# A change to a kernel

A Trainium2 kernel in raw Bass. Each change is traced through the code before it is run; then its result is given, and at the end why.

## The inputs

From the reference program:

~~~python
kernel_name = 'mk_cond_resid_d4_seqx_r8_154bd7'
~~~

The reference program's inputs, by name, type and shape:

~~~text
x: float32 [128, 32, 256]
itok_B_0_7: int32 [128]
itok_B_1_198: int32 [128]
itok_Bx257_0_4111: int32 [128, 257]
itok_B_37_3939: int32 [128]
itok_B_0_6: int32 [128]
L0_cond_weights: float32 [8, 32, 32]
L1_cond_weights: float32 [200, 32, 32]
L2_cond_Wq: float32 [256, 256]
L2_cond_Wk: float32 [128, 256]
L2_cond_Wv: float32 [128, 256]
L2_cond_Wo: float32 [256, 256]
L2_cond_q_norm_scale: float32 [32]
L2_cond_k_norm_scale: float32 [32]
L2_cond_k_blocks: float32 [4112, 4, 16, 32]
L2_cond_v_blocks: float32 [4112, 4, 16, 32]
L3_cond_W: float32 [256, 256]
L3_cond_A: float32 [8, 16, 256]
L3_cond_Bm: float32 [8, 256, 16]
L3_cond_scalings: float32 [8]
~~~

## The kernel

This version passes the check below. Parts that the changes do not touch are left out, as marked.

~~~python
from contextlib import ExitStack
import numpy as np
import concourse.bass as bass
from concourse import mybir
ALU = mybir.AluOpType
ACT = mybir.ActivationFunctionType
F32 = mybir.dt.float32
BF16 = mybir.dt.bfloat16
I32 = mybir.dt.int32
AX_X = mybir.AxisListType.X
P = 128
SEQS = 128
ROWS = 32
FEAT = 256
TILES = 32
PAIRS = TILES // 2
SPT = 4
HEADS, KVH, HD = 8, 4, 32
BLOCK = 16
BLKW = KVH * BLOCK * HD
NBLOCKS = 16 * 257
SLOTS = 257
WINDOW = 128
WB = 11
WS = 12
SPG = 8
GROUPS = SEQS // SPG
GR = SPG * WS
KEYS = WB * BLOCK
HALF = KEYS // 2
ENT = 3 * SEQS
FIRST_ENT = WINDOW // BLOCK
SKIP = 65536
ADAPTERS, RANK = 8, 16
UNITS = 12
UNITS_AT = ((0, 1), (2, 3), (4, 5), (6, 7), (8,), (9,), (10,), (11,))
NEG = -1.0e30
EPS = 1e-6
MAGIC = 12582912.0
TWO_PI = 6.283185307179586
PI2_HI = 6.28125
PI2_MID = float(np.float32(round((TWO_PI - PI2_HI) * 2**21) / 2**21))
PI2_LO = TWO_PI - PI2_HI - PI2_MID
class Chain:
    def __init__(self, engine, sem):
        self.engine, self.sem, self.base, self.n = engine, sem, 0, 0
    def mark(self, instruction):
        instruction.then_inc(self.sem, 1)
        self.n += 1
    def wait(self):
        self.engine.wait_ge(self.sem, self.base + self.n)
    def link(self, instruction):
        self.mark(instruction)
        self.wait()
    def start(self, base):
        self.base, self.n = base, 0
def spread(ap, axis, n):
    ap = ap.unsqueeze(axis)
    shape = list(ap.shape)
    shape[axis] = n
    return ap.broadcast_to(shape)
def drop(ap):
    return ap.rearrange("p o n -> p (o n)")
def wait_from(engine, sem, value):
    if isinstance(value, int) and value <= 0:
        return
    engine.wait_ge(sem, value)
def build(nc, x, subj, cond, table, lens, adapt, w0, w1, wq, wk, wv, wo, qns, kns, kblk, vblk,
          w3, la, lb, lsc, out):
    with ExitStack() as ctx:
        ctx.enter_context(nc.allow_non_contiguous_dma(reason="index columns and adapter factors"))
        def sb(name, shape, dt=F32):
            return ctx.enter_context(nc.sbuf_tensor(name, shape, dt))
        def sem(name):
            return ctx.enter_context(nc.semaphore(name))
        def dram(name, shape, dt=F32):
            return nc.dram_tensor(name, shape, dt).ap()
        d_mix = dram("mix_scratch", [2, SEQS, ROWS * ROWS])
        d_ent = dram("entry_scratch", [SEQS, 3])
        d_win = dram("window_scratch", [2, SEQS, WS], I32)
        d_row = dram("row_scratch", [SEQS, ROWS], I32)
        d_new = dram("new_scratch", [ENT * BLOCK, 2 * KVH * HD])
        xres = sb("xres", [P, TILES, FEAT])
        qtres = sb("qtres", [P, TILES, 256])
        block_in = sb("block_in", [P, 2, 2 * BLKW])
        blk_raw = block_in[:].rearrange("p a (k n) -> p a k n", k=2)
        turned = block_in[:, 1]
        r1 = sb("window", [P, 2 * 1536 + 1536 + 2 * 2048])
        region = r1[:, 0:2 * 4096].rearrange("p (a n) -> p a n", a=2)
        rp = sb("rope", [P, TILES * 4 * HD])
        rope = rp[:].rearrange("p (t w d) -> p t w d", w=4, d=HD)
        ident = sb("ident", [P, P])
        wqkvT = sb("wqkvT", [P, 2, 512])
        woT = sb("woT", [P, 2, 256])
        w3T = sb("w3T", [P, 2, 256])
        laT = sb("laT", [P, 2, P])
        lbT = sb("lbT", [P, 256])
        mixw = sb("mixw", [P, 2, TILES, ROWS])
        bdmask = sb("bdmask", [P, SPT, ROWS])
        maskA = sb("maskA", [96, SEQS, ROWS], BF16)
        maskB = sb("maskB", [96, BLOCK, WB], BF16)
        mask4 = sb("mask4", [96, 2, SPT, P], BF16)
        admask = sb("admask", [P, SEQS])
        rowidx = sb("rowidx", [P, TILES], I32)
        winidx = sb("winidx", [GR, 2, GROUPS], I32)
        rowcol = sb("rowcol", [P, 2], I32)
        wincol = sb("wincol", [GR, 2], I32)
        kT = r1[:, 0:2 * 1536].rearrange("p (u o r) -> p u o r", u=2, r=GR)
        vT = r1[:, 3072:3072 + SPG * KEYS].rearrange("p (b k) -> p b k", b=SPG)
        vnat = r1[:, 4608:4608 + 4096].rearrange("p (u n) -> p u n", u=2)
        q1 = qtres[:].rearrange("p a n -> p (a n)")
        used = [0]
        def tmp(n, dt=F32):
            a = q1[:, used[0]:used[0] + n]
            used[0] += n
            return a if dt == F32 else a.bitcast(dt)
        eqall = tmp(WB * ENT)
        blk_bc = tmp(ENT)
        e_plus = tmp(ENT)
# ... lines 120 to 185 left out
        qbd = rp[:, 0:2048].rearrange("p (a b c q) -> p a b c q", a=2, b=SPT, c=2)
        prob = rp[:, 2048:2048 + 4 * KEYS].rearrange("p (a c k) -> p a c k", a=2, c=2)
        negm = sb("negm", [P, 2, 2])
        sums = sb("sums", [P, 2, 2])
        rinv = sb("rinv", [P, 2, 2])
        probT = rp[0:HALF, 3072:4096].rearrange("p (a h c q) -> p a h c q", a=2, h=2, c=2)
        e1 = early[:].rearrange("p a b n -> p (a b n)")
        oT = e1[:, 256:512].rearrange("p (c n) -> p c n", c=2)
# ... lines 194 to 197 left out
        ps = [ctx.enter_context(nc.psum_tensor(f"bank{i}", [P, 512], F32)) for i in range(8)]
        psMix, psT, psQKV, psQT = [ps[0], ps[1]], [ps[2], ps[3]], [ps[4], ps[5]], [ps[6], ps[7]]
        psS = [ps[0], ps[1]]
        psP = [ps[2], ps[3]]
        psR = [ps[4], ps[5]]
        psO, psZ = ps[6], ps[7]
        s = {n: sem(n) for n in (
            "ld_mix", "ld_idx", "ld_w", "ld_x", "ld_x_rest", "consts", "maskA", "mix_gather", "mix_store", "mix_load",
            "ent_out", "ent_bc", "win_out", "win_in", "row_out", "row_in", "ent_idx", "angles", "trig",
            "blk_in0", "blk_in1", "blk_re", "blk_st0", "blk_st1", "wt_pe", "wt_ev", "pool_chain", "dve_chain",
            "wbd", "l0", "x1", "l1", "x2", "xcopy", "xt", "xte", "qkv", "square", "sumsq", "root", "norm",
            "swap", "roped", "vcopy", "qt", "qte", "scat0", "scat1", "vrow",
            "raw_v", "raw_k", "patched",
            "scores", "negmax", "expd", "pt", "pte", "pv", "unit", "unite", "qbd", "normed", "oT", "win_idx", "row_idx", "turned", "mask4", "qzero", "masks",
            "wo", "x3", "x3t", "x3te", "xa", "xam", "l3", "y", "out0", "out1")}
        s_scat = [s["scat0"], s["scat1"]]
        s_out = [s["out0"], s["out1"]]
        s_blk_in, s_blk_st = [s["blk_in0"], s["blk_in1"]], [s["blk_st0"], s["blk_st1"]]
        N_IDX, N_W = 11, 19
        X_FIRST = 6
        d_new_blocks = d_new.rearrange("(b s t) n -> s b (t n)", s=3, t=BLOCK)
        d_patched = d_new.rearrange("(e t) n -> e (t n)", t=BLOCK)
        kflat = kblk.rearrange("n g t d -> n (g t d)")
        vflat = vblk.rearrange("n g t d -> n (g t d)")
        def col(v):
            return v.rearrange("(b o) -> b o", o=1)
        def bcast(v, n):
            return v.partition_broadcast(n)
        block = ctx.enter_context(nc.Block())
        @block.sync
        def _(sp):
# ... lines 229 to 243 left out
            for o in range(2):
                for h in range(KVH):
                    sp.dma_start(wqkv_raw[HD * h:HD * h + HD, o, :],
                                 wq[HD * (2 * h + o):HD * (2 * h + o) + HD, :]).then_inc(wl, 16)
                for u in range(2):
                    sp.dma_start(wo_raw[:, o, P * u:P * u + P].rearrange("p (g d) -> p g d", d=HD),
                                 wo[P * o:P * o + P, :].rearrange("o (g u d) -> u o g d", u=2, d=HD)[u]).then_inc(wl, 16)
                sp.dma_start(w3_raw[:, o, :], w3[P * o:P * o + P, :]).then_inc(wl, 16)
                sp.dma_start(lb_raw[:, o, :].rearrange("p (a r) -> p a r", a=ADAPTERS),
# ... lines 253 to 267 left out
            for e in range(3):
                if e == 2:
                    sp.dma_start(xres[:, X_FIRST:TILES, :], x_rows[:, X_FIRST:TILES, :]).then_inc(s["ld_x_rest"], 16)
                sp.wait_ge(s["blk_re"], 2 * e + 2)
                sp.dma_start(d_new_blocks[e], region[:, (e + 1) % 2, :]).then_inc(s_blk_st[(e + 1) % 2], 16)
            sp.wait_ge(s["row_idx"], 1)
            sp.dma_start(d_row, rows_i[:]).then_inc(s["row_out"], 16)
            sp.wait_ge(s["win_idx"], 2)
            sp.dma_start(d_win.rearrange("k b i -> b k i"), win_i[:]).then_inc(s["win_out"], 16)
            sp.wait_ge(s["row_out"], 16)
            sp.dma_start(rowidx[:], d_row.rearrange("(t b) c -> (b c) t", b=SPT)).then_inc(s["row_in"], 16)
            sp.wait_ge(s["win_out"], 16)
            for k in range(2):
                sp.dma_start(winidx[:, k, :], d_win[k].rearrange("(g b) i -> (b i) g", b=SPG)).then_inc(s["win_in"], 16)
            def store(m, par):
                sp.wait_ge(s["y"], m + 1)
                sp.dma_start(out.rearrange("(t b) c f -> t (b c) f", b=SPT)[bass.ds(m, 1)].rearrange("t p f -> p (t f)"),
                             ys[:, par, :]).then_inc(s_out[par], 16)
            with sp.Fori(0, TILES // 2) as i:
                store(i * 2, 0)
                store(i * 2 + 1, 1)
            sp.wait_ge(s_out[0], 16 * TILES // 2)
            sp.wait_ge(s_out[1], 16 * TILES // 2)
        @block.gpsimd
        def _(pool):
            ch = Chain(pool, s["pool_chain"])
            g = nc.gpsimd
            kw = dict(allow_small_or_imprecise_dtypes=True)
            g.iota(rel, pattern=[[1, SLOTS]], base=0, channel_multiplier=0, **kw)
            g.iota(e_plus, pattern=[[1, ENT]], base=1, channel_multiplier=0, **kw)
            g.iota(own[:], pattern=[[1, 3]], base=1, channel_multiplier=3, **kw)
            g.iota(pidx[:, 0:1], pattern=[[0, 1]], base=0, channel_multiplier=1)
            g.iota(kmt[:], pattern=[[-1, ROWS]], base=0, channel_multiplier=1, **kw)
            g.iota(iota8[:], pattern=[[1, ADAPTERS]], base=0, channel_multiplier=0, **kw)
            g.iota(iotat[:], pattern=[[1, ROWS]], base=0, channel_multiplier=0, **kw)
            g.memset(v_upper.rearrange("p (b s) -> p b s", s=3)[:, :, 1:2], 99.0)
            g.memset(v_upper.rearrange("p (b s) -> p b s", s=3)[:, :, 2:3], 0.0)
# ... lines 305 to 307 left out
            for j in range(16):
                g.memset(invf[:, j:j + 1], float(np.float32(1.0) / np.float32(10000.0 ** (j / 16))))
            ch.mark(g.memset(ident[:], 0.0))
            ch.mark(g.memset(bdmask[:], 1.0))
            ch.link(g.memset(maskB[:], 0.0))
            ch.mark(g.affine_select(out=ident[:], in_=ident[:], compare_op=ALU.not_equal, fill=1.0, base=0,
                                    pattern=[[-1, P]], channel_multiplier=1))
            ch.mark(g.affine_select(out=bdmask[:], in_=bdmask[:], compare_op=ALU.is_ge, fill=0.0, base=0,
                                    pattern=[[-ROWS, SPT], [0, ROWS]], channel_multiplier=1))
            ch.link(g.affine_select(out=maskB[0:64], in_=maskB[0:64], compare_op=ALU.is_ge, fill=NEG, base=-1,
                                    pattern=[[1, BLOCK], [BLOCK, WB]], channel_multiplier=-1))
            ch.mark(g.affine_select(out=maskB[0:64], in_=maskB[0:64], compare_op=ALU.is_ge, fill=NEG, base=WINDOW,
                                    pattern=[[-1, BLOCK], [-BLOCK, WB]], channel_multiplier=1))
            ch.link(g.affine_select(out=bdmask[:], in_=bdmask[:], compare_op=ALU.is_ge, fill=0.0, base=ROWS - 1,
                                    pattern=[[ROWS, SPT], [0, ROWS]], channel_multiplier=-1))
            gates_set = g.memset(gates[:], 0.0)
            gates_set.then_inc(s["consts"], 1)
            pool.wait_ge(s["consts"], 1)
            ch.mark(g.iota(negk[64:96, :], pattern=[[0, 1]], base=0, channel_multiplier=-1, **kw))
            ch.link(g.affine_select(out=maskB[64:96], in_=maskB[64:96], compare_op=ALU.not_equal, fill=NEG, base=0,
                                    pattern=[[0, BLOCK], [1, WB]], channel_multiplier=-1))
            g.memset(gates[:], 0.0).then_inc(s["masks"], 1)
            pool.wait_ge(s["ld_mix"], 32)
            for l, w in ((0, w0), (1, w1)):
                g.indirect_dma_start(mix_raw[:, l, :], None, w.rearrange("n c d -> n (c d)"),
                                     bass.IndirectOffsetOnAxis(ap=mixi[:, l:l + 1], axis=0),
                                     bounds_check=w.shape[0] - 1, oob_is_err=False).then_inc(s["mix_gather"], 16)
            pool.wait_ge(s["ent_idx"], 1)
            def entry_gather(e):
                for kv, src in enumerate((kflat, vflat)):
                    g.indirect_dma_start(blk_raw[:, e % 2, kv, :], None, src,
                                         bass.IndirectOffsetOnAxis(ap=enti[:, e:e + 1], axis=0),
                                         bounds_check=NBLOCKS - 1, oob_is_err=False).then_inc(s_blk_in[e % 2], 16)
# ... lines 341 to 343 left out
            def gate():
                ch.wait()
                ch.mark(g.tensor_tensor(gates[0:1, 0:1], gates[0:1, 1:2], gates[0:1, 2:3], ALU.add))
            def mix_weights(n, j):
                wait_from(pool, s["l1"], n - 1)
                g.tensor_tensor(wbd[:, j].rearrange("p l (b d) -> p l b d", b=SPT),
                                spread(mixw[:, :, bass.ds(n, 1), :].rearrange("p l o d -> p l (o d)"), 2, SPT),
                                spread(bdmask[:], 1, 2), ALU.mult).then_inc(s["wbd"], 1)
            def swap(n, j):
                pool.wait_ge(s["norm"], n + 1)
                wait_from(pool,  s["roped"], n - 1)
                src = qn[:, j, :].rearrange("p (h u d) -> p h u d", u=2, d=16)
                dst = rs[:, j, :].rearrange("p (h u d) -> p h u d", u=2, d=16)
                for a, b, w in ((0, 8, 1), (8, 12, 3)):
                    for u in range(2):
                        ins = g.tensor_tensor(dst[:, a:b, u, :], src[:, a:b, 1 - u, :],
                                              spread(drop(rope[:, bass.ds(n, 1), w, 16 * u:16 * u + 16]), 1, b - a), ALU.mult)
                ins.then_inc(s["swap"], 1)
            def scatter(n, j, first):
                if not first:
                    pool.wait_ge(s_scat[j], (n - j) * 8)
                ch.link(g.tensor_copy(rowcol[:, j:j + 1], rowidx[:, bass.ds(n, 1)]))
                pool.wait_ge(s["roped"], n + 1)
                pool.wait_ge(s["vrow"], n + 1)
                gate()
                g.indirect_dma_start(d_new, bass.IndirectOffsetOnAxis(ap=rowcol[:, j:j + 1], axis=0),
                                     stage[:, j, 256:512], None, bounds_check=ENT * BLOCK - 1, oob_is_err=False
                                     ).then_inc(s_scat[j], 16)
            def part2(i, first, weights):
                for j in range(2):
                    swap(i * 2 + j, j)
                if weights:
                    for j in range(2):
                        mix_weights(i * 2 + 6 + j, j)
                if first:
                    pool.wait_ge(s["row_in"], 16)
                    pool.wait_ge(s_blk_st[0], 16)
                    pool.wait_ge(s_blk_st[1], 32)
                for j in range(2):
                    scatter(i * 2 + j, j, first)
# ... lines 384 to 388 left out
            def masks(m, par, first):
                if not first:
                    pool.wait_ge(s["scores"], m * 4 - 4)
                g.tensor_copy(mask4[:, par].rearrange("p b (r t) -> p b r t", r=4),
                              spread(maskA[:, bass.ds(m * SPT, SPT), :], 2, 4)).then_inc(s["mask4"], 1)
            def columns(grp):
                ch.link(g.tensor_copy(wincol[:], winidx[:, :, bass.ds(grp, 1)].rearrange("p k o -> p (k o)")))
                gate()
            def from_cache(grp):
                for kv, src, done in ((1, vflat, s["raw_v"]), (0, kflat, s["raw_k"])):
                    g.indirect_dma_start(blk_raw[0:GR, 0, kv, :], None, src,
                                         bass.IndirectOffsetOnAxis(ap=wincol[:, 0:1], axis=0),
                                         bounds_check=NBLOCKS - 1, oob_is_err=False).then_inc(done, 16)
            def from_patched(grp):
                pool.wait_ge(s["turned"], grp * 2 + 2)
                gate()
                g.indirect_dma_start(turned[0:GR, :], None, d_patched,
                                     bass.IndirectOffsetOnAxis(ap=wincol[:, 1:2], axis=0),
                                     bounds_check=ENT - 1, oob_is_err=False).then_inc(s["patched"], 16)
            def fetch(grp, m=None):
                from_patched(grp)
                if m is not None:
                    masks(m, 0, False)
                pool.wait_ge(s["patched"], grp * 16 + 16)
                gate()
                columns(grp + 1)
                from_cache(grp + 1)
# ... lines 416 to 451 left out
        def _(act):
            a = nc.scalar
            for n, (dst, w) in enumerate(((wqkvT[:, 0, :], 512), (wqkvT[:, 1, :], 512),
# ... lines 455 to 457 left out
                if dst is not None:
                    a.copy(dst, ps[n % 2][:, 0:w]).then_inc(s["wt_ev"], 1)
                else:
                    a.copy(laT[:].rearrange("p c n -> p (c n)"), ps[n % 2][:, 0:256])
                    a.copy(lbT[:], ps[n % 2][:, 256:512]).then_inc(s["wt_ev"], 1)
            act.wait_ge(s["angles"], 1)
            a.activation(sinb, ang, ACT.Sin)
            a.activation(cosb, kq, ACT.Sin, bias=halfpi[:], scale=-1.0).then_inc(s["trig"], 1)
            def entry_out(e):
# ... lines 467 to 470 left out
                if e == 2:
                    act.wait_ge(s_blk_st[1], 16)
                for kv in range(2):
                    a.copy(region[:, (e + 1) % 2, :].rearrange("p (t k g d) -> p k t g d", t=BLOCK, k=2, g=KVH)[:, kv],
                           blk_raw[:, e % 2, kv, :].rearrange("p (g t d) -> p t g d", g=KVH, d=HD)).then_inc(s["blk_re"], 1)
            def xT_out(n, j):
                act.wait_ge(s["xt"], n + 1)
                wait_from(act, s["qkv"], n - 1)
                a.copy(x2T[:, j].rearrange("p c n -> p (c n)"), psT[j][:, 0:256]).then_inc(s["xte"], 1)
            def keep_x(n, j):
                act.wait_ge(s["x2"], n + 1)
                a.copy(xres[:, bass.ds(n, 1), :].rearrange("p t f -> p (t f)"), x2s[:, j, :]).then_inc(s["xcopy"], 1)
            def squares(n, j):
                act.wait_ge(s["qkv"], n + 1)
                wait_from(act, s["sumsq"], n - 1)
                a.activation(sq[:, j, :], psQKV[j][:, 0:384], ACT.Square).then_inc(s["square"], 1)
            def values(n, j):
                wait_from(act, s["vrow"], n - 1)
                a.copy(vnew[:, j, :], psQKV[j][:, 384:512]).then_inc(s["vcopy"], 1)
            def value_rows(n, j, i):
                act.wait_ge(s["vcopy"], n + 1)
                wait_from(act, s_scat[j], i * 16)
                a.copy(stage[:, j, 384:512], vnew[:, j, :]).then_inc(s["vrow"], 1)
            def root(n, j):
                act.wait_ge(s["sumsq"], n + 1)
                wait_from(act, s["norm"], n - 1)
                a.activation(sd[:, j, :], ss[:, j, :], ACT.Sqrt, bias=epsb[:], scale=1.0 / HD).then_inc(s["root"], 1)
            def qT_out(n, j):
                act.wait_ge(s["qt"], n + 1)
                a.copy(qtres[:, bass.ds(n, 1), :].rearrange("p o n -> p (o n)"), psQT[j][:, 0:256]).then_inc(s["qte"], 1)
            def part2(i, s1, s2, s3, s4):
                if s3:
                    for j in range(2):
                        value_rows(i * 2 + j, j, i)
                for j in range(2):
                    if s2:
                        squares(i * 2 + 2 + j, j)
                        values(i * 2 + 2 + j, j)
                if s4:
                    for j in range(2):
                        qT_out(i * 2 - 2 + j, j)
                if s1:
                    for j in range(2):
                        xT_out(i * 2 + 4 + j, j)
                if s2:
                    for j in range(2):
                        root(i * 2 + 2 + j, j)
                if s1:
                    for j in range(2):
                        keep_x(i * 2 + 4 + j, j)
# ... lines 521 to 524 left out
            part2(-1, True, True, False, False)
            part2(0, True, True, True, False)
            with act.Fori(1, PAIRS - 2) as i:
                part2(i, True, True, True, True)
            part2(PAIRS - 2, False, True, True, True)
            part2(PAIRS - 1, False, False, True, True)
            part2(PAIRS, False, False, False, True)
            def unit_out(grp, par, u):
                act.wait_ge(s["unit"], grp * UNITS + (u + 1))
                src = psR[u % 2]
                if u < 4:
                    ins = a.copy(vT[:, :, 4 * u * WB:4 * (u + 1) * WB].rearrange("p b (o i) -> p o b i", i=WB),
                                 src[:, 0:4 * GR].rearrange("p (o b i) -> p o b i", o=4, b=SPG)[:, :, :, 0:WB])
                elif u < 8:
                    if not (isinstance(grp, int) and grp < 2):
                        act.wait_ge(s["scores"], grp * SPG - SPG)
                    ins = a.copy(kT[:, par, 4 * (u - 4):4 * (u - 3), :].rearrange("p o r -> p (o r)"), src[:, 0:4 * GR])
                else:
                    if not (isinstance(grp, int) and grp < 2):
                        act.wait_ge(s["pv"], grp * SPG - SPG)
                    ins = a.copy(vnat[0:HALF, par, 512 * (u - 8):512 * (u - 7)], src[0:HALF, :])
                ins.then_inc(s["unite"], 1)
            def exps(n, b):
                act.wait_ge(s["negmax"], n + 1)
                if not (isinstance(n, int) and n < 2):
                    act.wait_ge(s["pt"], n - 1)
                for c in range(2):
                    ins = a.activation(prob[:, b % 2, c, :], psS[b % 2][:, c * KEYS:(c + 1) * KEYS], ACT.Exp,
                                       bias=negm[:, b % 2, c:c + 1],
                                       accum_out=sums[:, b % 2, c:c + 1])
                ins.then_inc(s["expd"], 1)
            def heads_out(m):
                act.wait_ge(s["pv"], m * 4 + 4)
                wait_from(act, s["wo"], m)
                a.copy(oT.rearrange("p u (b t) -> p b u t", b=SPT),
                       psO[:, 0:256].rearrange("p (b u t) -> p b u t", b=SPT, u=2)).then_inc(s["oT"], 1)
            def x3T_out(m):
                act.wait_ge(s["x3t"], m + 1)
                wait_from(act, s["l3"], m)
                a.copy(x3T.rearrange("p c n -> p (c n)"), psZ[:, 256:512]).then_inc(s["x3te"], 1)
            def group(grp, par, first, last):
                for b in range(SPG):
                    n = grp * SPG + b
                    if not (last and b == SPG - 1):
                        exps(n + 1, b + 1)
# ... lines 570 to 575 left out
                    if b % 4 == 0 and not (first and b == 0):
                        heads_out(t)
            act.wait_ge(s_blk_st[0], 16)
            act.wait_ge(s_blk_st[1], 32)
            for u in range(UNITS):
                unit_out(0, 0, u)
# ... lines 582 to 592 left out
        def _(dve):
# ... lines 594 to 636 left out
            for t in range(2):
                for w, src in ((0, cosb), (1, sinb)):
                    ins = v.tensor_tensor(
                        rope[:, :, 2 * t + w, :].rearrange("p t (u d) -> p t u d", u=2),
                        spread(src, 2, 2),
                        spread(nscale[:, t, w, :].rearrange("p (u d) -> p u d", u=2), 1, TILES), ALU.mult)
            ins.then_inc(s["trig"], 1)
            link(v.scalar_tensor_tensor(out=j8[:], in0=iota8[:], scalar=pf[:, 2:3], in1=sc_bc[:], op0=ALU.is_equal,
                                        op1=ALU.mult, accum_out=pf[:, 3:4]))
            ch.mark(v.tensor_scalar(admask[:], ad_f[:], pf[:, 2:3], pf[:, 3:4], ALU.is_equal, ALU.mult))
            def turn(grp, kv):
                dve.wait_ge(s["raw_v" if kv else "raw_k"], grp * 16 + 16)
                if not (isinstance(grp, int) and grp < 1):
                    dve.wait_ge(s["unit"], grp * UNITS - (8 if kv else 4))
                v.tensor_copy(turned[0:GR, :].rearrange("p (t k g d) -> p k t g d", t=BLOCK, k=2, g=KVH)[:, kv],
                              blk_raw[0:GR, 0, kv, :].rearrange("p (g t d) -> p t g d", g=KVH, d=HD)).then_inc(s["turned"], 1)
            def add1(n, j):
                dve.wait_ge(s["l0"], n + 1)
                wait_from(dve, s["l1"], n - 1)
                v.tensor_tensor(x1s[:, j, :], xres[:, bass.ds(n, 1), :].rearrange("p o f -> p (o f)"),
                                psMix[j][:, 0:256], ALU.add).then_inc(s["x1"], 1)
            def add2(n, j):
                dve.wait_ge(s["l1"], n + 1)
                wait_from(dve, s["xt"], n - 1)
                wait_from(dve, s["xcopy"], n - 1)
                v.tensor_tensor(x2s[:, j, :], x1s[:, j, :], psMix[j][:, 0:256], ALU.add).then_inc(s["x2"], 1)
            def sumsq(n, j):
                dve.wait_ge(s["square"], n + 1)
                wait_from(dve, s["root"], n - 1)
                v.tensor_reduce(ss[:, j, :], sq[:, j, :].rearrange("p (h d) -> p h d", d=HD), axis=AX_X,
                                op=ALU.add).then_inc(s["sumsq"], 1)
            def norm(n, j):
                dve.wait_ge(s["root"], n + 1)
                ch.link(v.reciprocal(ri[:, j, :], sd[:, j, :]))
                wait_from(dve, s["swap"], n - 1)
                v.tensor_tensor(qn[:, j, :].rearrange("p (h d) -> p h d", d=HD),
                                psQKV[j][:, 0:384].rearrange("p (h d) -> p h d", d=HD),
                                spread(ri[:, j, :], 2, HD), ALU.mult
                                ).then_inc(s["norm"], 1)
            def rotate(n, j):
                dve.wait_ge(s["norm"], n + 1)
                for a_, b_, w in ((0, 8, 0), (8, 12, 2)):
                    ch.mark(v.tensor_tensor(rc[:, j, 32 * a_:32 * b_].rearrange("p (h d) -> p h d", d=HD),
                                            qn[:, j, 32 * a_:32 * b_].rearrange("p (h d) -> p h d", d=HD),
                                            spread(drop(rope[:, bass.ds(n, 1), w, :]), 1, b_ - a_), ALU.mult))
            def finish(n, j, i):
                ch.wait()
                dve.wait_ge(s["swap"], n + 1)
                wait_from(dve, s["qt"], n - 1)
                wait_from(dve, s_scat[j], i * 16)
                v.tensor_tensor(stage[:, j, 0:384], rc[:, j, :], rs[:, j, :], ALU.add).then_inc(s["roped"], 1)
            def part2(i, s1, s2, s3):
                if s1:
                    for j in range(2):
                        add1(i * 2 + 4 + j, j)
                if s3:
                    for j in range(2):
                        rotate(i * 2 + j, j)
                if s1:
                    for j in range(2):
                        add2(i * 2 + 4 + j, j)
                if s2:
                    for j in range(2):
                        sumsq(i * 2 + 2 + j, j)
                if s3:
                    for j in range(2):
                        finish(i * 2 + j, j, i)
                if s2:
                    for j in range(2):
                        norm(i * 2 + 2 + j, j)
# ... lines 707 to 745 left out
            T = lambda k: tok[:, k, :]
# ... lines 747 to 789 left out
            def queries(m, par, first):
                if not first:
                    dve.wait_ge(s["scores"], m * 4 - 4)
                for h in range(KVH):
                    ins = v.tensor_copy(
                        qbd[32 * h:32 * h + 32, par, :, h // 2, 64 * (h % 2):64 * (h % 2) + 64].rearrange("p b (u t) -> p b u t", u=2),
                        qtres[32 * h:32 * h + 32, bass.ds(m, 1), :].rearrange("p o (u b t) -> p (o b) u t", u=2, b=SPT))
                    if h < KVH - 1:
                        ch.mark(ins)
                ins.then_inc(s["qbd"], 1)
            def maxes(n, b):
                dve.wait_ge(s["scores"], n + 1)
                v.tensor_reduce(negm[:, b % 2, :], psS[b % 2][:, 0:2 * KEYS].rearrange("p (c k) -> p c k", c=2),
                                axis=AX_X, op=ALU.max, negate=True).then_inc(s["negmax"], 1)
            def probT_out(n, b):
                dve.wait_ge(s["pt"], n + 1)
                if not (isinstance(n, int) and n < 2):
                    dve.wait_ge(s["pv"], n - 1)
                v.tensor_copy(probT[:, b % 2].rearrange("p a c q -> p (a c q)"), psP[b % 2][0:HALF, :]).then_inc(s["pte"], 1)
            def normalise(n, b):
                dve.wait_ge(s["expd"], n + 1)
                ch.link(v.reciprocal(rinv[:, b % 2, :], sums[:, b % 2, :]))
                v.tensor_tensor(prob[:, b % 2], prob[:, b % 2], spread(rinv[:, b % 2, :], 2, KEYS), ALU.mult
                                ).then_inc(s["normed"], 1)
            def add3(m):
                dve.wait_ge(s["wo"], m + 1)
                v.tensor_tensor(x3s, xres[:, bass.ds(m, 1), :].rearrange("p o f -> p (o f)"), psZ[:, 0:256],
                                ALU.add).then_inc(s["x3"], 1)
            def adapt_in(m):
                dve.wait_ge(s["xa"], m + 1)
                v.tensor_tensor(xam.rearrange("p (b t) -> p b t", b=SPT), psZ[:, 0:P].rearrange("p (b t) -> p b t", b=SPT),
                                spread(admask[:, bass.ds(m * SPT, SPT)], 2, ROWS),
                                ALU.mult).then_inc(s["xam"], 1)
            def add4(m, par):
                dve.wait_ge(s["l3"], m + 1)
                if isinstance(m, int) and m < 2:
                    pass
                else:
                    dve.wait_ge(s_out[par], (m - par) * 8)
                v.tensor_tensor(ys[:, par, :], x3s, psZ[:, 256:512], ALU.add).then_inc(s["y"], 1)
            def group(grp, first, last, turns):
                for b in range(SPG):
                    n = grp * SPG + b
                    if not (last and b == SPG - 1):
                        maxes(n + 1, b + 1)
                    k, t = b % 4, grp * 2 + (b // 4 - 1)
                    if k == 0 and not first:
                        add4(t - 1, b // 4)
                    if not (first and b < 4):
                        if k == 1:
                            add3(t)
                        if k == 3:
                            adapt_in(t)
                    if k == 2 and not (last and b > 4):
                        queries(grp * 2 + (b // 4 + 1), (b // 4 + 1) % 2, first and b < 4)
                    if turns and b in (3, 4):
                        turn(grp + 2, 4 - b)
                    if not (last and b == SPG - 1):
                        normalise(n + 1, b + 1)
                    probT_out(n, b)
            dve.wait_ge(s["qte"], TILES)
            dve.wait_ge(s["xcopy"], TILES)
            dve.wait_ge(s["qzero"], 1)
            queries(0, 0, True)
            for kv in (1, 0):
                turn(1, kv)
            maxes(0, 0)
            normalise(0, 0)
            group(0, True, False, True)
            base = ch.base + ch.n
            with dve.Fori(1, GROUPS - 2) as grp:
                ch.start(base + (grp - 1) * 14)
                group(grp, False, False, True)
                assert ch.n == 14
            ch.start(base + 14 * (GROUPS - 3))
            group(GROUPS - 2, False, False, False)
            group(GROUPS - 1, False, True, False)
            add4(TILES - 2, 0)
            add3(TILES - 1)
# ... lines 869 to 871 left out
        def _(pe):
            t_ = nc.tensor
            pe.wait_ge(s["consts"], 1)
            pe.wait_ge(s["ld_w"], 16 * N_W)
# ... lines 876 to 887 left out
            def mix0(n, j):
                pe.wait_ge(s["wbd"], n + 1)
                wait_from(pe, s["x2"], n - 1)
                t_.matmul(psMix[j][:, 0:256], wbd[:, j, 0, :],
                          xres[:, bass.ds(n, 1), :].rearrange("p o f -> p (o f)"), start=True, stop=True).then_inc(s["l0"], 1)
            def mix1(n, j):
                pe.wait_ge(s["x1"], n + 1)
                t_.matmul(psMix[j][:, 0:256], wbd[:, j, 1, :], x1s[:, j, :], start=True, stop=True
                          ).then_inc(s["l1"], 1)
            def xT(n, j):
                pe.wait_ge(s["x2"], n + 1)
                wait_from(pe, s["xte"], n - 1)
                for c in range(2):
                    ins = t_.transpose(psT[j][:, P * c:P * c + P], x2s[:, j, P * c:P * c + P], ident[:])
                ins.then_inc(s["xt"], 1)
            def qkv(n, j):
                pe.wait_ge(s["xte"], n + 1)
                wait_from(pe, s["norm"], n - 1)
                wait_from(pe, s["vcopy"], n - 1)
                for c in range(2):
                    ins = t_.matmul(psQKV[j][:, :], x2T[:, j, c, :], wqkvT[:, c, :], start=(c == 0), stop=(c == 1))
                ins.then_inc(s["qkv"], 1)
            def qT(n, j):
                pe.wait_ge(s["roped"], n + 1)
                wait_from(pe, s["qte"], n - 1)
                for u in range(2):
                    ins = t_.transpose(psQT[j][:, P * u:P * u + P], stage[:, j, P * u:P * u + P], ident[:])
                ins.then_inc(s["qt"], 1)
            def part2(i, s1, s2, s4):
                if s1:
                    for j in range(2):
                        mix0(i * 2 + 4 + j, j)
                if s2:
                    qkv(i * 2 + 2, 0)
                if s4:
                    for j in range(2):
                        qT(i * 2 - 2 + j, j)
                if s1:
                    for j in range(2):
                        mix1(i * 2 + 4 + j, j)
                if s2:
                    qkv(i * 2 + 3, 1)
                if s1:
                    for j in range(2):
                        xT(i * 2 + 4 + j, j)
# ... lines 933 to 937 left out
            part2(1, True, True, True)
            with pe.Fori(2, PAIRS - 2) as i:
                part2(i, True, True, True)
            part2(PAIRS - 2, False, True, True)
            part2(PAIRS - 1, False, False, True)
            part2(PAIRS, False, False, True)
            pe.wait_ge(s["qte"], TILES)
            pe.wait_ge(s["norm"], TILES)
            def unit(grp, u, first):
                if not (first and u < 2):
                    pe.wait_ge(s["unite"], grp * UNITS + (u - 1))
                if u == 0:
                    pe.wait_ge(s["patched"], grp * 16 + 16)
                if u < 8:
                    kv = 1 if u < 4 else 0
                    for o in range(4):
                        off = 4 * (u % 4) + o
                        ins = t_.transpose(psR[u % 2][:, o * GR:(o + 1) * GR], turned[0:GR, P * (2 * off + kv):P * (2 * off + kv) + P],
                                           ident[0:GR, 0:GR])
                else:
                    if u == 8:
                        pe.wait_ge(s["unite"], grp * UNITS + 4)
                    for k in range(2):
                        b = 2 * (u - 8) + k
                        for h in range(2):
                            ins = t_.transpose(psR[u % 2][0:HALF, P * (2 * k + h):P * (2 * k + h) + P],
                                               vT[:, b, HALF * h:HALF * h + HALF], ident[:])
                ins.then_inc(s["unit"], 1)
            def scores(n, b, par, grp, m):
                if not (isinstance(n, int) and n < 2):
                    pe.wait_ge(s["expd"], n - 1)
                if b % 4 == 0:
                    pe.wait_ge(s["qbd"], m + 1)
                    pe.wait_ge(s["mask4"], m + 1)
                if b == 0:
                    pe.wait_ge(s["unite"], grp * UNITS + 8)
                both = psS[b % 2][:, 0:2 * KEYS].rearrange("p (c k) -> p c k", c=2)
                t_.matmul(both, mask4[:, (b // 4) % 2, b % 4, :], spread(maskB[:].rearrange("p o i -> p (o i)"), 1, 2),
                          start=True, stop=True, skip_group_check=True)
                for c in range(2):
                    ins = t_.matmul(psS[b % 2][:, c * KEYS:(c + 1) * KEYS], qbd[:, (b // 4) % 2, b % 4, c, :],
                                    kT[:, par, :, WS * b:WS * b + WB],
                                    start=False, stop=True, skip_group_check=True)
                ins.then_inc(s["scores"], 1)
            def probs_T(n, b):
                pe.wait_ge(s["normed"], n + 1)
                if not (isinstance(n, int) and n < 2):
                    pe.wait_ge(s["pte"], n - 1)
                for h in range(2):
                    for c in range(2):
                        ins = t_.transpose(psP[b % 2][0:HALF, 256 * h + P * c:256 * h + P * c + P],
                                           prob[:, b % 2, c, HALF * h:HALF * h + HALF], ident[:])
                ins.then_inc(s["pt"], 1)
            def values(n, b, par, grp, m):
                pe.wait_ge(s["pte"], n + 1)
                if b == 0:
                    pe.wait_ge(s["unite"], grp * UNITS + UNITS)
                if b % 4 == 0:
                    wait_from(pe, s["oT"], m)
                for h in range(2):
                    for g_ in range(KVH):
                        ins = t_.matmul(psO[HD * g_:HD * g_ + HD, 64 * (b % 4):64 * (b % 4) + 64],
                                        vnat[0:HALF, par, 256 * b + P * h + HD * g_:256 * b + P * h + HD * g_ + HD],
                                        probT[:, b % 2, h, g_ // 2, 64 * (g_ % 2):64 * (g_ % 2) + 64],
                                        start=(h == 0), stop=(h == 1), skip_group_check=True)
                ins.then_inc(s["pv"], 1)
            def project(m):
                pe.wait_ge(s["oT"], m + 1)
                wait_from(pe, s["y"], m)
                for c in range(2):
                    ins = t_.matmul(psZ[:, 0:256], oT[:, c, :], woT[:, c, :], start=(c == 0), stop=(c == 1))
                ins.then_inc(s["wo"], 1)
            def x3_T(m):
                pe.wait_ge(s["x3"], m + 1)
                wait_from(pe, s["y"], m)
                for c in range(2):
                    ins = t_.transpose(psZ[:, 256 + P * c:256 + P * c + P], x3s[:, P * c:P * c + P], ident[:])
                ins.then_inc(s["x3t"], 1)
            def adapter(m):
                pe.wait_ge(s["x3te"], m + 1)
                for c in range(2):
                    ins = t_.matmul(psZ[:, 0:P], laT[:, c, :], x3T[:, c, :], start=(c == 0), stop=(c == 1))
                ins.then_inc(s["xa"], 1)
            def last(m):
                pe.wait_ge(s["xam"], m + 1)
                for c in range(2):
                    t_.matmul(psZ[:, 256:512], x3T[:, c, :], w3T[:, c, :], start=(c == 0), stop=False)
                t_.matmul(psZ[:, 256:512], xam, lbT[:], start=False, stop=True).then_inc(s["l3"], 1)
            def group(grp, par, first, final):
                for b in range(SPG):
# ... lines 1028 to 1060 left out
_INS = ("x", "itok_B_0_7", "itok_B_1_198", "itok_Bx257_0_4111", "itok_B_37_3939", "itok_B_0_6",
# ... lines 1062 to 1064 left out
def kernel(**inputs):
# ... lines 1066 to 1071 left out
    for name in _INS:
        a = _np.ascontiguousarray(inputs[name])
        arrays[f"in_{name}"] = a
        args.append(nc.dram_tensor(f"in_{name}", a.shape, _mybir.dt.from_np(a.dtype), kind="ExternalInput").ap())
    out = nc.dram_tensor("out", (SEQS, ROWS, FEAT), _mybir.dt.float32, kind="ExternalOutput").ap()
# ... lines 1077 to 1080 left out
~~~

## The check

Each version is built for the chip and then run in the instruction-level simulator with its race detector on. The run must end, and the outputs must be finite and agree with the reference within bounds. A version can fail by a data race, a semaphore race, a deadlock, NaN or inf, wrong values, a read of memory that it has not written, or a refusal by the build. The simulator fills memory that was never written with NaN and refuses most reads of bytes that still belong to an earlier tile.

## Change 1, to the kernel above

~~~diff
--- before.py
+++ after.py
@@ -32,8 +32,8 @@
 FIRST_ENT = WINDOW // BLOCK
 SKIP = 65536
 ADAPTERS, RANK = 8, 16
-UNITS = 12
-UNITS_AT = ((0, 1), (2, 3), (4, 5), (6, 7), (8,), (9,), (10,), (11,))
+UNITS = 4
+UNITS_AT = ((), (), (0, 1), (2, 3), (), (), (), ())
 NEG = -1.0e30
 EPS = 1e-6
 MAGIC = 12582912.0
@@ -98,16 +98,15 @@
         mixw = sb("mixw", [P, 2, TILES, ROWS])
         bdmask = sb("bdmask", [P, SPT, ROWS])
         maskA = sb("maskA", [96, SEQS, ROWS], BF16)
-        maskB = sb("maskB", [96, BLOCK, WB], BF16)
+        maskB = sb("maskB", [96, WB, BLOCK], BF16)
         mask4 = sb("mask4", [96, 2, SPT, P], BF16)
         admask = sb("admask", [P, SEQS])
         rowidx = sb("rowidx", [P, TILES], I32)
         winidx = sb("winidx", [GR, 2, GROUPS], I32)
         rowcol = sb("rowcol", [P, 2], I32)
         wincol = sb("wincol", [GR, 2], I32)
-        kT = r1[:, 0:2 * 1536].rearrange("p (u o r) -> p u o r", u=2, r=GR)
-        vT = r1[:, 3072:3072 + SPG * KEYS].rearrange("p (b k) -> p b k", b=SPG)
-        vnat = r1[:, 4608:4608 + 4096].rearrange("p (u n) -> p u n", u=2)
+        kT = r1[:, 0:2 * GR * BLOCK].rearrange("p (u r t) -> p u r t", u=2, t=BLOCK)
+        vnat = r1[0:HALF, 2 * GR * BLOCK:2 * GR * BLOCK + 2 * SPG * 256].rearrange("p (u b h n) -> p u b h n", u=2, b=SPG, h=2)
         q1 = qtres[:].rearrange("p a n -> p (a n)")
         used = [0]
         def tmp(n, dt=F32):
@@ -207,7 +206,7 @@
             "blk_in0", "blk_in1", "blk_re", "blk_st0", "blk_st1", "wt_pe", "wt_ev", "pool_chain", "dve_chain",
             "wbd", "l0", "x1", "l1", "x2", "xcopy", "xt", "xte", "qkv", "square", "sumsq", "root", "norm",
             "swap", "roped", "vcopy", "qt", "qte", "scat0", "scat1", "vrow",
-            "raw_v", "raw_k", "patched",
+            "raw_v", "raw_k", "patched", "v_out", "v_in",
             "scores", "negmax", "expd", "pt", "pte", "pv", "unit", "unite", "qbd", "normed", "oT", "win_idx", "row_idx", "turned", "mask4", "qzero", "masks",
             "wo", "x3", "x3t", "x3te", "xa", "xam", "l3", "y", "out0", "out1")}
         s_scat = [s["scat0"], s["scat1"]]
@@ -216,6 +215,7 @@
         N_IDX, N_W = 11, 19
         X_FIRST = 6
         d_new_blocks = d_new.rearrange("(b s t) n -> s b (t n)", s=3, t=BLOCK)
+        d_val = dram("value_scratch", [2, GR * BLOCK, KVH * HD])
         d_patched = d_new.rearrange("(e t) n -> e (t n)", t=BLOCK)
         kflat = kblk.rearrange("n g t d -> n (g t d)")
         vflat = vblk.rearrange("n g t d -> n (g t d)")
@@ -283,9 +283,30 @@
                 sp.wait_ge(s["y"], m + 1)
                 sp.dma_start(out.rearrange("(t b) c f -> t (b c) f", b=SPT)[bass.ds(m, 1)].rearrange("t p f -> p (t f)"),
                              ys[:, par, :]).then_inc(s_out[par], 16)
-            with sp.Fori(0, TILES // 2) as i:
-                store(i * 2, 0)
-                store(i * 2 + 1, 1)
+            def values_out(grp, par):
+                sp.wait_ge(s["patched"], grp * 16 + 16)
+                sp.dma_start(d_val[par].rearrange("(r t) n -> r t n", t=BLOCK),
+                             turned[0:GR, :].rearrange("p (t k n) -> p k t n", t=BLOCK, k=2)[:, 1]).then_inc(s["v_out"], 16)
+            def values_in(grp, par):
+                sp.wait_ge(s["v_out"], grp * 16 + 16)
+                keys = d_val[par].rearrange("(b k) n -> k b n", b=SPG)
+                for h in range(2):
+                    sp.dma_start(vnat[:, par, :, h, :], keys[HALF * h:HALF * h + HALF]).then_inc(s["v_in"], 16)
+            def step(grp, par):
+                store(grp * 2 - 2, 0)
+                values_out(grp + 1, 1 - par)
+                store(grp * 2 - 1, 1)
+                values_in(grp + 1, 1 - par)
+            sp.wait_ge(s_blk_st[0], 16)
+            sp.wait_ge(s_blk_st[1], 32)
+            for grp in range(2):
+                values_out(grp, grp)
+                values_in(grp, grp)
+            with sp.Fori(0, GROUPS // 2 - 1) as two:
+                step(two * 2 + 1, 1)
+                step(two * 2 + 2, 0)
+            for m in range(TILES - 4, TILES):
+                store(m, m % 2)
             sp.wait_ge(s_out[0], 16 * TILES // 2)
             sp.wait_ge(s_out[1], 16 * TILES // 2)
         @block.gpsimd
@@ -315,9 +336,9 @@
             ch.mark(g.affine_select(out=bdmask[:], in_=bdmask[:], compare_op=ALU.is_ge, fill=0.0, base=0,
                                     pattern=[[-ROWS, SPT], [0, ROWS]], channel_multiplier=1))
             ch.link(g.affine_select(out=maskB[0:64], in_=maskB[0:64], compare_op=ALU.is_ge, fill=NEG, base=-1,
-                                    pattern=[[1, BLOCK], [BLOCK, WB]], channel_multiplier=-1))
+                                    pattern=[[BLOCK, WB], [1, BLOCK]], channel_multiplier=-1))
             ch.mark(g.affine_select(out=maskB[0:64], in_=maskB[0:64], compare_op=ALU.is_ge, fill=NEG, base=WINDOW,
-                                    pattern=[[-1, BLOCK], [-BLOCK, WB]], channel_multiplier=1))
+                                    pattern=[[-BLOCK, WB], [-1, BLOCK]], channel_multiplier=1))
             ch.link(g.affine_select(out=bdmask[:], in_=bdmask[:], compare_op=ALU.is_ge, fill=0.0, base=ROWS - 1,
                                     pattern=[[ROWS, SPT], [0, ROWS]], channel_multiplier=-1))
             gates_set = g.memset(gates[:], 0.0)
@@ -325,7 +346,7 @@
             pool.wait_ge(s["consts"], 1)
             ch.mark(g.iota(negk[64:96, :], pattern=[[0, 1]], base=0, channel_multiplier=-1, **kw))
             ch.link(g.affine_select(out=maskB[64:96], in_=maskB[64:96], compare_op=ALU.not_equal, fill=NEG, base=0,
-                                    pattern=[[0, BLOCK], [1, WB]], channel_multiplier=-1))
+                                    pattern=[[1, WB], [0, BLOCK]], channel_multiplier=-1))
             g.memset(gates[:], 0.0).then_inc(s["masks"], 1)
             pool.wait_ge(s["ld_mix"], 32)
             for l, w in ((0, w0), (1, w1)):
@@ -395,7 +416,7 @@
                 ch.link(g.tensor_copy(wincol[:], winidx[:, :, bass.ds(grp, 1)].rearrange("p k o -> p (k o)")))
                 gate()
             def from_cache(grp):
-                for kv, src, done in ((1, vflat, s["raw_v"]), (0, kflat, s["raw_k"])):
+                for kv, src, done in ((0, kflat, s["raw_k"]), (1, vflat, s["raw_v"])):
                     g.indirect_dma_start(blk_raw[0:GR, 0, kv, :], None, src,
                                          bass.IndirectOffsetOnAxis(ap=wincol[:, 0:1], axis=0),
                                          bounds_check=NBLOCKS - 1, oob_is_err=False).then_inc(done, 16)
@@ -531,18 +552,10 @@
             part2(PAIRS, False, False, False, True)
             def unit_out(grp, par, u):
                 act.wait_ge(s["unit"], grp * UNITS + (u + 1))
-                src = psR[u % 2]
-                if u < 4:
-                    ins = a.copy(vT[:, :, 4 * u * WB:4 * (u + 1) * WB].rearrange("p b (o i) -> p o b i", i=WB),
-                                 src[:, 0:4 * GR].rearrange("p (o b i) -> p o b i", o=4, b=SPG)[:, :, :, 0:WB])
-                elif u < 8:
-                    if not (isinstance(grp, int) and grp < 2):
-                        act.wait_ge(s["scores"], grp * SPG - SPG)
-                    ins = a.copy(kT[:, par, 4 * (u - 4):4 * (u - 3), :].rearrange("p o r -> p (o r)"), src[:, 0:4 * GR])
-                else:
-                    if not (isinstance(grp, int) and grp < 2):
-                        act.wait_ge(s["pv"], grp * SPG - SPG)
-                    ins = a.copy(vnat[0:HALF, par, 512 * (u - 8):512 * (u - 7)], src[0:HALF, :])
+                if not (isinstance(grp, int) and grp < 2):
+                    act.wait_ge(s["scores"], grp * SPG - SPG)
+                ins = a.copy(kT[:, par, :, 4 * u:4 * u + 4].rearrange("p r o -> p o r"),
+                             psR[u % 2][:, 0:4 * GR].rearrange("p (o r) -> p o r", o=4))
                 ins.then_inc(s["unite"], 1)
             def exps(n, b):
                 act.wait_ge(s["negmax"], n + 1)
@@ -647,7 +660,10 @@
             def turn(grp, kv):
                 dve.wait_ge(s["raw_v" if kv else "raw_k"], grp * 16 + 16)
                 if not (isinstance(grp, int) and grp < 1):
-                    dve.wait_ge(s["unit"], grp * UNITS - (8 if kv else 4))
+                    if kv:
+                        dve.wait_ge(s["v_out"], grp * 16)
+                    else:
+                        dve.wait_ge(s["unit"], grp * UNITS)
                 v.tensor_copy(turned[0:GR, :].rearrange("p (t k g d) -> p k t g d", t=BLOCK, k=2, g=KVH)[:, kv],
                               blk_raw[0:GR, 0, kv, :].rearrange("p (g t d) -> p t g d", g=KVH, d=HD)).then_inc(s["turned"], 1)
             def add1(n, j):
@@ -842,8 +858,8 @@
                             adapt_in(t)
                     if k == 2 and not (last and b > 4):
                         queries(grp * 2 + (b // 4 + 1), (b // 4 + 1) % 2, first and b < 4)
-                    if turns and b in (3, 4):
-                        turn(grp + 2, 4 - b)
+                    if turns and b in (4, 5):
+                        turn(grp + 2, b - 4)
                     if not (last and b == SPG - 1):
                         normalise(n + 1, b + 1)
                     probT_out(n, b)
@@ -851,7 +867,7 @@
             dve.wait_ge(s["xcopy"], TILES)
             dve.wait_ge(s["qzero"], 1)
             queries(0, 0, True)
-            for kv in (1, 0):
+            for kv in range(2):
                 turn(1, kv)
             maxes(0, 0)
             normalise(0, 0)
@@ -948,20 +964,9 @@
                     pe.wait_ge(s["unite"], grp * UNITS + (u - 1))
                 if u == 0:
                     pe.wait_ge(s["patched"], grp * 16 + 16)
-                if u < 8:
-                    kv = 1 if u < 4 else 0
-                    for o in range(4):
-                        off = 4 * (u % 4) + o
-                        ins = t_.transpose(psR[u % 2][:, o * GR:(o + 1) * GR], turned[0:GR, P * (2 * off + kv):P * (2 * off + kv) + P],
-                                           ident[0:GR, 0:GR])
-                else:
-                    if u == 8:
-                        pe.wait_ge(s["unite"], grp * UNITS + 4)
-                    for k in range(2):
-                        b = 2 * (u - 8) + k
-                        for h in range(2):
-                            ins = t_.transpose(psR[u % 2][0:HALF, P * (2 * k + h):P * (2 * k + h) + P],
-                                               vT[:, b, HALF * h:HALF * h + HALF], ident[:])
+                for o in range(4):
+                    ins = t_.transpose(psR[u % 2][:, o * GR:(o + 1) * GR],
+                                       turned[0:GR, 2 * P * (4 * u + o):2 * P * (4 * u + o) + P], ident[0:GR, 0:GR])
                 ins.then_inc(s["unit"], 1)
             def scores(n, b, par, grp, m):
                 if not (isinstance(n, int) and n < 2):
@@ -970,13 +975,13 @@
                     pe.wait_ge(s["qbd"], m + 1)
                     pe.wait_ge(s["mask4"], m + 1)
                 if b == 0:
-                    pe.wait_ge(s["unite"], grp * UNITS + 8)
+                    pe.wait_ge(s["unite"], grp * UNITS + UNITS)
                 both = psS[b % 2][:, 0:2 * KEYS].rearrange("p (c k) -> p c k", c=2)
                 t_.matmul(both, mask4[:, (b // 4) % 2, b % 4, :], spread(maskB[:].rearrange("p o i -> p (o i)"), 1, 2),
                           start=True, stop=True, skip_group_check=True)
                 for c in range(2):
                     ins = t_.matmul(psS[b % 2][:, c * KEYS:(c + 1) * KEYS], qbd[:, (b // 4) % 2, b % 4, c, :],
-                                    kT[:, par, :, WS * b:WS * b + WB],
+                                    kT[:, par, WS * b:WS * b + WB, :],
                                     start=False, stop=True, skip_group_check=True)
                 ins.then_inc(s["scores"], 1)
             def probs_T(n, b):
@@ -991,13 +996,13 @@
             def values(n, b, par, grp, m):
                 pe.wait_ge(s["pte"], n + 1)
                 if b == 0:
-                    pe.wait_ge(s["unite"], grp * UNITS + UNITS)
+                    pe.wait_ge(s["v_in"], grp * 32 + 32)
                 if b % 4 == 0:
                     wait_from(pe, s["oT"], m)
                 for h in range(2):
                     for g_ in range(KVH):
                         ins = t_.matmul(psO[HD * g_:HD * g_ + HD, 64 * (b % 4):64 * (b % 4) + 64],
-                                        vnat[0:HALF, par, 256 * b + P * h + HD * g_:256 * b + P * h + HD * g_ + HD],
+                                        vnat[:, par, b, h, HD * g_:HD * g_ + HD],
                                         probT[:, b % 2, h, g_ // 2, 64 * (g_ % 2):64 * (g_ % 2) + 64],
                                         start=(h == 0), stop=(h == 1), skip_group_check=True)
                 ins.then_inc(s["pv"], 1)
~~~

### Trace

1. Hunks in order.
- `UNITS` goes from 12 to 4, and `UNITS_AT` places units at slots 2 and 3.
- `maskB` becomes [96, WB, BLOCK]. `kT` becomes (u, r, t). `vT` goes. `vnat` becomes [88, 2, 8, 2, 128] in `r1`.
- Semaphores `v_out` and `v_in` are new, as is DRAM `d_val` [2, 1536, 128].
- SP gets `values_out`, `values_in`, `step` and a new loop.
- The three `affine_select` patterns of `maskB` swap axes. `from_cache` fetches K before V.
- `unit_out` copies only K. `turn` waits on `v_out` for V and on `unit` for K, and moves to slots 4 and 5, K first.
- PE `unit` transposes only K. `scores` waits for 4 units. `values` waits on `v_in`.

2. Layout. Is the key order the same everywhere? The mask row is `(o i)` over [WB, BLOCK], so key = 16·slot + offset. `kT[:, par, WS*b:WS*b+WB, :]` gives 11×16 = 176 keys in that order. `d_val` rows are `(r t)`, r = 12b + i, and `"(b k) n -> k b n"` with b = 8 gives k = 192 per sequence; rows 0..87 and 88..175 are loaded for h = 0 and 1. All three orders agree. The patterns `[[BLOCK, WB], [1, BLOCK]]`, `[[-BLOCK, WB], [-1, BLOCK]]` and `[[1, WB], [0, BLOCK]]` are the old ones with axes swapped.

3. Shapes and space. `kT` takes 2·96·16 = 3072 columns; `vnat` takes 3072..7168 inside the 8704 of `r1`. The source `turned[0:GR,:]` as (t 16, k 2, n 128) fills 4096 columns, and its slice is [96,16,128], equal to the `d_val` view. Each load is [88, 8, 128] on both sides. Partition is dim 0 on the SBUF side. A K unit reads columns from 256·(4u+o), 128 wide: the K half. These are legal.

4. `region` overlaps `kT` and `vnat`. Could a load overwrite it while a store still reads it? SP runs `sp.wait_ge(s_blk_st[0], 16)` and `sp.wait_ge(s_blk_st[1], 32)` before the first `values_out`, covering entry stores 0, 1 and 2. ScalarE keeps its own such waits before unit 0.

5. `turned` is read by DMA and rewritten by DVE and the gather. Is the V half reused too early? `turn(grp, 1)` waits `v_out` ≥ 16·grp, which is `values_out(0..grp-1)` complete. The K half waits `unit` ≥ 4·grp, all K transposes of grp-1. `from_patched(grp)` waits `turned` ≥ 2grp+2, so the gather over both halves follows both. Closed by those waits.

6. Loop trips on SP. `two` runs 0..6, so `step` covers grp 1..14, storing m = 0..27 and loading groups 2..15; the tail stores 28..31. Every group and tile appears once.

7. Can it deadlock? In DVE group grp, `add4(2grp-2)` is at slot 0 and `add4(2grp-1)` at slot 4. V turn of grp+2 at slot 5 needs `v_out` ≥ 16(grp+2), thus `values_out(grp+1)`, which SP issues after y ≥ 2grp-1 from slot 0. `values_in(grp+1)` needs y ≥ 2grp from slot 4, before PE wants it in group grp+1. K turn at slot 4 needs the units of slots 2 and 3. No cycle in the printed lines; the PE and pool group bodies are left out.

8. Reuse of `vnat`. `values_in(grp+1)` overwrites the bytes of group grp-1. SP has waited y ≥ 2grp; `y` of tile 2grp-1 descends from `oT`, for which `heads_out` waits `pv` ≥ 8grp, all of group grp-1. Ordered. For `d_val`, `values_out(grp+1)` follows y ≥ 2grp-1, thus `pv` ≥ 8grp-4, and the first `values` of group grp-1 waited on `v_in` ≥ 32·grp. This leans on the meaning of that count.

9. So what does `v_in` mean? Both groups' loads increment one semaphore: 2 DMAs × 16 per group. PE for group 0 runs `pe.wait_ge(s["v_in"], grp * 32 + 32)`, that is 32. Can group 1's loads be in flight before that wait has passed? SP issues `values_in(0)` and does not wait on `v_in`. It next waits `patched` ≥ 32, issues `values_out(1)`, waits `v_out` ≥ 32 and issues `values_in(1)`.

10. Is there a hidden chain from group 0's loads to that issue? `patched` of group 1 needs `turned` ≥ 4; those turns need `v_out` ≥ 16, `unit` ≥ 4 and the raw gathers, and DVE does them before `maxes(0, 0)`. None of these waits on `v_in`, `pv` or anything after PE's `values(0)`. Pool's driver lines are partly left out, but the printed steady-state text can be tested alone.

11. Middle trip, grp = 5: SP issues `values_in(6)` after y ≥ 10, giving `pv` ≥ 40, which is group 4 finished. `turn(6)` ran in DVE group 4, after at most the waits for group 4. PE's wait for group 5 is `v_in` ≥ 192, with 160 from groups 0..4. The two loads of group 5 and the two of group 6 can all be outstanding. 16 from `h=0` of group 5 plus 16 from `h=0` of group 6 reach 192 while `h=1` of group 5 is still landing.

12. Does the SP queue order them? The Trainium skill's DMA page says completion is not FIFO per issuing engine, and that two in-flight DMAs sharing one semaphore let a count pass before the earlier has landed; it asks for one semaphore per in-flight slot. The neighbouring `s_out`, `s_scat` and `s_blk_st` are split by parity, `v_in` is not. A matching issue order closes nothing here.

13. By contrast, `v_out` and `patched`: SP itself waits `v_out` before its next `values_out`, and `patched(grp+1)` follows `turned`, which follows `values_out(grp)`, issued after the earlier `patched` wait. Both are clean.

14. Weighing. Layout, bounds, `turned`, region and loop counts hold. The one fault is the PE wait on `v_in`: increments of group grp+1 are not ordered after the wait for group grp. An early pass would also expose `vnat` to a read before its load, but what the detector should meet first is the wait that different increments can satisfy. Forecast: a semaphore race on `v_in`.

Verdict before the run: it fails with a semaphore race (chance of passing: 14 in 100).

### Result

The version failed with a semaphore race.

~~~text
SemaphoreRace: SP (I-120) increments semaphore 153:v_in from 32 to 48 and is not ordered after PE (I-2582)'s wait for it >= 32, which can be met by SP (I-115) (incremented it to 16), SP (I-116) (incremented it to 32) and also by SP (I-116) (incremented it to 32) and this update: on hardware the wait may pass after either.
~~~

## Trying a fix

Steps 9 to 11 found this fault: SP's I-115 and I-116 are group 0's loads, I-120 is group 1's first, raising `v_in` from 32 to 48 unordered with PE's wait for 32. Each parity of `vnat` needs its own semaphore and count.

~~~diff
--- before.py
+++ after.py
@@ -207,8 +207,9 @@
             "wbd", "l0", "x1", "l1", "x2", "xcopy", "xt", "xte", "qkv", "square", "sumsq", "root", "norm",
             "swap", "roped", "vcopy", "qt", "qte", "scat0", "scat1", "vrow",
-            "raw_v", "raw_k", "patched", "v_out", "v_in",
+            "raw_v", "raw_k", "patched", "v_out", "v_in0", "v_in1",
             "scores", "negmax", "expd", "pt", "pte", "pv", "unit", "unite", "qbd", "normed", "oT", "win_idx", "row_idx", "turned", "mask4", "qzero", "masks",
             "wo", "x3", "x3t", "x3te", "xa", "xam", "l3", "y", "out0", "out1")}
         s_scat = [s["scat0"], s["scat1"]]
+        s_v_in = [s["v_in0"], s["v_in1"]]
         s_out = [s["out0"], s["out1"]]
         s_blk_in, s_blk_st = [s["blk_in0"], s["blk_in1"]], [s["blk_st0"], s["blk_st1"]]
@@ -292,5 +293,5 @@
                 keys = d_val[par].rearrange("(b k) n -> k b n", b=SPG)
                 for h in range(2):
-                    sp.dma_start(vnat[:, par, :, h, :], keys[HALF * h:HALF * h + HALF]).then_inc(s["v_in"], 16)
+                    sp.dma_start(vnat[:, par, :, h, :], keys[HALF * h:HALF * h + HALF]).then_inc(s_v_in[par], 16)
             def step(grp, par):
                 store(grp * 2 - 2, 0)
@@ -997,5 +998,5 @@
                 pe.wait_ge(s["pte"], n + 1)
                 if b == 0:
-                    pe.wait_ge(s["v_in"], grp * 32 + 32)
+                    pe.wait_ge(s_v_in[par], (grp - par) * 16 + 32)
                 if b % 4 == 0:
                     wait_from(pe, s["oT"], m)
~~~

Each semaphore gains 32 per two groups, so `(grp - par) * 16 + 32` counts exactly the loads of that parity. The loads of `grp + 2` follow `y` >= 2·grp + 2, hence `pv` of group grp and its wait. The risks are one more semaphore, and that the left-out PE driver likely, not certainly, passes `par` as a plain integer equal to the group's parity. A fault hidden behind the first message is also possible, but the traced orders hold. Chance of passing: 85 in 100.

The patched version passed the check.

The run confirms that the split by parity cures the fault; the patched version was not run on a chip. It gives up no overlap and keeps the change. The cause's "Steps 9 to 11" takes in step 11, whose loads are already ordered, and "needs its own semaphore" is too strong: an SP wait for `v_in` >= 32 before `values_in(1, 1)` would also do, since it orders group 1's increments after the two that PE's wait counts. That `par` is the group's parity rests on left-out lines.

## Why change 1 failed

Among DMA loads that share one semaphore, as here, an increment that a `>=` wait does not count must be ordered after that wait or after the increments it counts. The Trainium skill's DMA page gives the reason: completion is not FIFO per issuing engine, so DMAs in flight on one semaphore can fill each other's count.

Before the change `vnat` was filled by ScalarE copies whose `unite` increments came in order.

The trace in hindsight. Steps 9 and 10 decided it: the prologue pair, a wait for 32, and no chain back from PE.

Step 11 is false: "can all be outstanding". `values_in(6)` needs `y` ≥ 10, from `add4(9)` at slot 4 of DVE group 5. Just before, at slot 3, `probT_out` of n = 43 waits `pv` ≥ 42, and `values` of n = 40 had to pass the 192 wait first. Steady-state loads are therefore ordered, so step 14's "increments of group grp+1" holds only for group 0 against group 1.

Step 10 noted that the Pool driver is partly left out; the message settles that no chain there orders the pair. Step 7's PE and Pool bodies are also unseen; the patched version ran to its end with no deadlock.

To carry over. When loads are double-buffered on one DMA semaphore, check the prologue separately: the steady loop may order the next load after the wait while the prologue issues both slots at once. Give each in-flight slot its own semaphore, or order the later slot's increments after the wait or after the increments that it counts.
